# A change to a kernel

A Trainium2 kernel in Tile for eight cores. Each change is traced through the code before it is run; then its result is given, and at the end why.

## The inputs

From the reference program:

~~~python
kernel_name = 'mk_cond_resid_d1_seqx_r2_6301cc'
_drawn_inputs = setup_float32
def setup_float32(seed: int=0):
    np.random.seed(seed)
    _w = jnp.asarray
    def _rec_inputs():
        import jax
        import jax.numpy as jnp
        _rk = jax.random.key(0)
        x = -0.0002928 + 1 * jax.random.normal(jax.random.fold_in(_rk, 1), (8, 512, 512), jnp.float32)
        _lenS = 512 - jax.random.randint(jax.random.fold_in(_rk, 7), (8,), 0, max(1, 512 // 4) + 1, jnp.int32)
        _lenS2 = 512 - jax.random.randint(jax.random.fold_in(_rk, 8), (8,), 0, max(1, 512 // 4) + 1, jnp.int32)
        cond_1024 = 0.0061147 + 1.02565 * jax.random.normal(jax.random.fold_in(_rk, 11), (8, 512), jnp.float32)
        return (x, cond_1024)
    x, cond_1024 = _rec_inputs()
    def _L0_cond_setup():
        import jax, jax.numpy as jnp
        import numpy as np
        D_MODEL = 512
        NUM_HEADS = 16
        HEAD_DIM = D_MODEL // NUM_HEADS
        def _split_heads(t):
            B, S, _ = t.shape
            return t.reshape(B, S, NUM_HEADS, HEAD_DIM).transpose(0, 2, 1, 3)
        key = jax.random.key(0)
        ks = jax.random.split(key, 8)
        B, S = (4, 512)
        scale = 1.0 / np.sqrt(D_MODEL)
        return {'x': jax.random.normal(ks[0], (B, S, D_MODEL), jnp.float32), 'tokens': jax.random.normal(ks[1], (B, 1, D_MODEL), jnp.float32), 'Wq': jax.random.normal(ks[2], (D_MODEL, D_MODEL), jnp.float32) * scale, 'bq': jnp.zeros((D_MODEL,), jnp.float32), 'Wk': jax.random.normal(ks[3], (D_MODEL, D_MODEL), jnp.float32) * scale, 'bk': jnp.zeros((D_MODEL,), jnp.float32), 'Wv': jax.random.normal(ks[4], (D_MODEL, D_MODEL), jnp.float32) * scale, 'bv': jnp.zeros((D_MODEL,), jnp.float32)}
    _L0_cond_all = _L0_cond_setup()
    _L0_cond_in = {k: v for k, v in _L0_cond_all.items() if k in ('Wq', 'bq', 'Wk', 'bk', 'Wv', 'bv')}
    del _L0_cond_all
    return {'x': x, 'cond_1024': cond_1024, 'L0_cond_Wq': _L0_cond_in['Wq'], 'L0_cond_bq': _L0_cond_in['bq'], 'L0_cond_Wk': _L0_cond_in['Wk'], 'L0_cond_bk': _L0_cond_in['bk'], 'L0_cond_Wv': _L0_cond_in['Wv'], 'L0_cond_bv': _L0_cond_in['bv']}
def setup_float32(seed=0):
    import zlib
    import numpy as np
    out = dict(_drawn_inputs(seed))
    spreads = {'L0_cond_bq': (0.0, 0.38), 'L0_cond_bk': (0.0, 0.8), 'L0_cond_bv': (0.0, 0.1)}
    factors = {}
    for name, (base, spread) in spreads.items():
        noise = np.random.default_rng([zlib.crc32(name.encode()), seed]).standard_normal(out[name].shape)
        drawn = base * np.exp(spread * noise) if base else spread * noise
        out[name] = jnp.asarray(drawn.astype(out[name].dtype))
    for name, factor in factors.items():
        out[name] = (out[name] * factor).astype(out[name].dtype)
    return out
def setup_inputs():
    return {k: jnp.asarray(v).astype(jnp.bfloat16) for k, v in setup_float32(0).items()}
~~~

## The kernel

This version passes the check below.

~~~python
import math
import concourse.bass as bass
from concourse import mybir
from concourse.libnrt import (
    PhysicalAddress,
    get_dma_mask_from_physical,
    logical_to_physical_core_id,
)
from concourse.masks import make_identity
BF = mybir.dt.bfloat16
F32 = mybir.dt.float32
ACT = mybir.ActivationFunctionType
ALU = mybir.AluOpType
ENG = mybir.EngineType
R = 8
S = 512
D = 512
H = 16
HD = 32
P = 128
NT = S // P
NG = 4
ARMS = 128
C2 = 2 * P
def input_shard_spec():
    return {}
def _peer(arm, rank):
    lg = arm.logical - arm.logical % 8 + rank
    phys = logical_to_physical_core_id(lg, node_id_4=arm.node_id_4, trn_type="TRN2")
    return PhysicalAddress.from_phys(phys, node_id=arm.node_id_4)
def _mask(arm, src, dst):
    return get_dma_mask_from_physical(_peer(arm, src).phys, _peer(arm, dst).phys)
def kernel(tc, ins, outs):
    nc = tc.nc
    x, cond = ins["x"], ins["cond_1024"]
    wq, wk, wv = ins["L0_cond_Wq"], ins["L0_cond_Wk"], ins["L0_cond_Wv"]
    bq, bv = ins["L0_cond_bq"], ins["L0_cond_bv"]
    ov = outs[0][:, :, :].rearrange("r (t p) d -> p t r d", p=P)
    scale = 1.0 / math.sqrt(HD)
    with (
        tc.sbuf_pool(name="const", bufs=1) as const,
        tc.sbuf_pool(name="work", bufs=3) as work,
        tc.sbuf_pool(name="probs", bufs=20) as probs,
        tc.psum_pool(name="ps_s", bufs=3) as ps_s,
        tc.psum_pool(name="ps_m", bufs=2) as ps_m,
    ):
        recv_a = [const.tile([P, R, 2, C2], BF, name=f"recv_a{k}") for k in range(2)]
        recv_b = [const.tile([P, R, C2], BF, name=f"recv_b{k}") for k in range(NT)]
        xT = [const.tile([P, NT, S // 2], BF, name=f"xT{k}") for k in range(2)]
        w0T = [const.tile([P, NT, P], BF, name=f"w0T{k}") for k in range(2)]
        wqT = const.tile([P, NT, D - P], BF, name="wqT")
        wkT = const.tile([P, NT, D - P], BF, name="wkT")
        wvT = const.tile([P, NT, D], BF, name="wvT")
        w0 = const.tile([P, 2, D], BF, name="w0")
        xs = const.tile([P, NT, D], BF, name="xs")
        bvb = const.tile([P, D], BF, name="bvb")
        xb = const.tile([P, NT, D], F32, name="xb")
        tT = const.tile([P, NT], BF, name="tT")
        bqT = const.tile([P, NT], BF, name="bqT")
        vsb = [const.tile([P, NT, H // 2, HD + 1], BF, name=f"vsb{c}") for c in range(2)]
        ident = const.tile([P, P], BF, name="ident")
        junk = const.tile([P, S], BF, name="junk")
        dummy = const.tile([P, 1], F32, name="dummy")
        def piece_a(q):
            return recv_a[q // 2][:, 0, q % 2]
        h = S // 2
        with tc.manual_schedule(engines={ENG.SP, ENG.Pool}):
            nc.sync.dma_start(w0[:, 1], wk[0:P, :])
            nc.gpsimd.dma_start(w0[:, 0], wq[0:P, :])
            for arm in tc.SwitchCoreId([ENG.SP, ENG.Pool], n=ARMS):
                me = arm.logical % R
                nc.sync.dma_start_transpose(xT[0][:], x[me, 0:h])
                nc.sync.dma_start_transpose(xT[1][:], x[me, h:])
                nc.gpsimd.dma_start(
                    tT[:], cond[me].rearrange("(t p) -> p t", p=P), allow_slow_non_contiguous=True
                )
            nc.gpsimd.dma_start(bqT[:], bq[:].rearrange("(t p) -> p t", p=P), allow_slow_non_contiguous=True)
            nc.sync.dma_start_transpose(wkT[:], wk[P:D, :])
            nc.sync.dma_start_transpose(wqT[:], wq[P:D, :])
            nc.sync.dma_start_transpose(wvT[:], wv[:, :])
            for arm in tc.SwitchCoreId([ENG.SP], n=ARMS):
                nc.sync.dma_start(xs[:], x[arm.logical % R].rearrange("(t p) d -> p t d", p=P))
            nc.sync.dma_start(bvb[:], bv[:].partition_broadcast(P))
        nc.vector.memset(junk[:], 0.0)
        nc.vector.memset(dummy[:], 0.0)
        make_identity(nc, ident[:])
        nc.scalar.activation(dummy[:], dummy[:], ACT.Exp)
        for c in range(2):
            nc.gpsimd.memset(vsb[c][:, :, :, HD : HD + 1], 1.0)
        for t in range(NT):
            nc.gpsimd.tensor_tensor(xb[:, t], xs[:, t], bvb[:], op=ALU.add)
        qT = [[const.tile([P, h], BF, name=f"qT{g}_{k}") for k in range(2)] for g in range(NG)]
        kT = [[const.tile([P, h], BF, name=f"kT{g}_{k}") for k in range(2)] for g in range(NG)]
        pts = {}
        def w_cols(n, g):
            if g == 0:
                return w0T[n]
            return (wqT, wkT)[n][:, :, (g - 1) * P : g * P]
        def proj(n, g, k):
            w = w_cols(n, g)
            ps = ps_m.tile([P, h], F32, name="ps", tag="m")
            for kt in range(NT):
                nc.tensor.matmul(ps[:], w[:, kt], xT[k][:, kt], start=kt == 0, stop=kt == NT - 1)
            if n:
                if g == 0 and k == 0:
                    nc.scalar.copy(kT[g][k][:], ps[:])
                else:
                    nc.vector.tensor_copy(kT[g][k][:], ps[:])
            else:
                nc.vector.tensor_scalar(qT[g][k][:], ps[:], qb[:, g : g + 1], None, op0=ALU.add)
        def proj_k(g):
            for k in range(2):
                proj(1, g, k)
        def proj_q(g):
            for k in range(2):
                proj(0, g, k)
        def bias_q(g0, g1):
            if g0 == 0:
                pb = ps_s.tile([P, 2, NT, P], F32, name="s")[:, 0, 0]
            else:
                pb = ps_m.tile([P, NG], F32, name="pb", tag="m")
            for g in range(g0, g1):
                w = w_cols(0, g)
                for kt in range(NT):
                    nc.tensor.matmul(pb[:, g : g + 1], w[:, kt], tT[:, kt : kt + 1], start=kt == 0, stop=kt == NT - 1)
            nc.vector.scalar_tensor_tensor(
                qb[:, g0:g1], bqT[:, g0:g1], 2.0, pb[:, g0:g1], op0=ALU.mult, op1=ALU.add
            )
        def proj_v(t, c):
            cs = slice(c * C2, (c + 1) * C2)
            ts = slice((t % 2) * P, (t % 2 + 1) * P)
            pv = ps_m.tile([P, C2], F32, name="pv", tag="m")
            for kt in range(NT):
                nc.tensor.matmul(pv[:], xT[t // 2][:, kt, ts], wvT[:, kt, cs], start=kt == 0, stop=kt == NT - 1)
            nc.vector.tensor_copy(vsb[c][:, t, :, 0:HD], pv[:].rearrange("p (h d) -> p h d", d=HD))
        def score_mms(i, s, kts):
            g, q = divmod(i, NT)
            for kt in kts:
                for hh in range(4):
                    r = slice(hh * HD, (hh + 1) * HD)
                    nc.tensor.matmul(
                        s[hh // 2][:, hh % 2, kt],
                        kT[g][kt // 2][r, (kt % 2) * P : (kt % 2 + 1) * P],
                        qT[g][q // 2][r, (q % 2) * P : (q % 2 + 1) * P],
                        start=True,
                        stop=True,
                        skip_group_check=True,
                    )
        def score_tiles(i):
            pts[i] = [probs.tile([P, 2, NT, P], BF, name="pt") for _ in range(2)]
            return [ps_s.tile([P, 2, NT, P], F32, name="s") for _ in range(2)]
        def scores(i):
            s = score_tiles(i)
            score_mms(i, s, range(NT))
            for j in range(2):
                nc.scalar.activation(pts[i][j][:], s[j][:], ACT.Exp, scale=scale)
        def weigh(i):
            g, q = divmod(i, NT)
            acc = ps_m.tile([P, 4, HD + 1], F32, name="acc", tag="m")
            for hh in range(4):
                for kt in range(NT):
                    nc.tensor.matmul(
                        acc[:, hh],
                        pts[i][hh // 2][:, hh % 2, kt],
                        vsb[g // 2][:, kt, 4 * (g % 2) + hh],
                        start=kt == 0,
                        stop=kt == NT - 1,
                        skip_group_check=True,
                    )
            rec = work.tile([P, 4, 1], F32, name="rec")
            nc.vector.reciprocal(rec[:], acc[:, :, HD : HD + 1])
            tmp = work.tile([P, 4, HD], F32, name="tmp")
            nc.vector.tensor_tensor(tmp[:], acc[:, :, 0:HD], rec[:].broadcast_to([P, 4, HD]), op=ALU.mult)
            dst = piece_a(q) if g < 2 else recv_b[q][:, 0]
            nc.vector.tensor_tensor(
                dst[:, (g % 2) * P : (g % 2 + 1) * P],
                tmp[:].rearrange("p h d -> p (h d)"),
                xb[:, q, g * P : (g + 1) * P],
                op=ALU.add,
            )
        qb = const.tile([P, NG], F32, name="qb")
        with tc.collective(replica_groups=[list(range(R))], shared_outs=[t[:] for t in recv_a + recv_b], sems=7) as cc:
            done = cc.sems[6]
            def exchange(slot, mine, slots, whole, stores):
                for arm in tc.SwitchCoreId([ENG.Pool, ENG.SP], n=ARMS):
                    me = arm.logical % R
                    if me:
                        to = _peer(arm, 0)
                        cc.remote_dma(
                            slots(me),
                            mine,
                            remote_sem=cc.sems[slot],
                            pid=to.pnc,
                            routing_id=to.rid,
                            dma_engine_mask=_mask(arm, me, 0),
                            local_sem=done,
                        )
                        cc.wait_inc(
                            done,
                            bin(_mask(arm, me, 0)).count("1"),
                            acquire_for_writing=[mine],
                            block_collective=slot == 5,
                        )
                    else:
                        if slot == 0:
                            cc.wait_entry_barrier(synchronizes=[t[:] for t in recv_a + recv_b])
                        n = sum(bin(_mask(arm, r, 0)).count("1") for r in range(1, R))
                        cc.wait_inc(cc.sems[slot], n, acquire=[whole])
                        for dst, src in stores:
                            nc.sync.dma_start(dst, src)
            def send_a(k):
                exchange(
                    k,
                    recv_a[k][:, 0].rearrange("p t c -> p (t c)"),
                    lambda r: recv_a[k][:, r].rearrange("p t c -> p (t c)"),
                    recv_a[k][:],
                    [(ov[:, 2 * k + t, :, 0:C2], recv_a[k][:, :, t]) for t in range(2)],
                )
            def send_b(q):
                exchange(2 + q, recv_b[q][:, 0], lambda r: recv_b[q][:, r], recv_b[q][:], [(ov[:, q, :, C2:D], recv_b[q][:])])
            with tc.manual_schedule(engines={ENG.PE, ENG.Activation}):
                warm = ps_m.tile([P, S], F32, name="warm", tag="m")
                def spin(n):
                    for _ in range(n):
                        nc.tensor.matmul(warm[:], junk[:, 0:P], junk[:], start=True, stop=True)
                spin(5)
                for n in (1, 0):
                    tp = ps_s.tile([P, 2, NT, P], BF, name="s")
                    for kt in range(NT):
                        nc.tensor.transpose(tp[:, 0, kt], w0[:, n, kt * P : (kt + 1) * P], ident[:])
                    nc.vector.tensor_copy(w0T[n][:], tp[:, 0])
                    spin(1)
                proj(1, 0, 0)
                bias_q(0, 1)
                proj(0, 0, 0)
                s0 = score_tiles(0)
                score_mms(0, s0, range(2))
                for j in range(2):
                    nc.scalar.activation(pts[0][j][:, :, 0:2], s0[j][:, :, 0:2], ACT.Exp, scale=scale)
                proj(1, 0, 1)
                score_mms(0, s0, range(2, NT))
                for j in range(2):
                    nc.scalar.activation(pts[0][j][:, :, 2:], s0[j][:, :, 2:], ACT.Exp, scale=scale)
                proj(0, 0, 1)
                plan = {
                    0: [(proj_k, 1)],
                    1: [(bias_q, 1, NG), (proj_q, 1)],
                    2: [(proj_v, 0, 0), (proj_v, 1, 0)],
                    3: [(proj_v, 2, 0), (proj_v, 3, 0)],
                    4: [(weigh, 0), (weigh, 1), (weigh, 2)],
                    5: [(proj_k, 2), (weigh, 3)],
                    6: [(proj_q, 2)],
                    7: [(weigh, 4), (weigh, 5), (send_a, 0), (weigh, 6)],
                    8: [(weigh, 7), (send_a, 1), (proj_v, 0, 1)],
                    9: [(proj_k, 3), (proj_v, 1, 1)],
                    10: [(proj_q, 3)],
                    11: [(proj_v, 2, 1), (proj_v, 3, 1), (weigh, 8)],
                    12: [(weigh, 9), (weigh, 10)],
                    13: [(weigh, 12), (send_b, 0), (weigh, 11)],
                    14: [(weigh, 13), (send_b, 1)],
                    15: [(weigh, 14), (send_b, 2), (weigh, 15), (send_b, 3)],
                }
                for w in range(NG * NT):
                    if w + 1 < NG * NT:
                        scores(w + 1)
                    for f, *a in plan[w]:
                        f(*a)
~~~

## The check

Each version is built for the chip and then run in the instruction-level simulator with its race detector on. The run must end, and the outputs must be finite and agree with the reference within bounds. A version can fail by a data race, a semaphore race, a deadlock, NaN or inf, wrong values, a read of memory that it has not written, or a refusal by the build. The simulator fills memory that was never written with NaN and refuses most reads of bytes that still belong to an earlier tile. Tile gives a tile its slot at its first write; tiles of one tag take their slots in the order in which the code first writes them, while other ready work may be reordered; a deadlock over slots is found when the kernel is built. The race detector takes semaphore waits and drains, with what follows from them, as order. Queue order serves between TensorE's matmuls and transposes, except in the row-tile case below; on another engine it does not order a compute instruction's write after an earlier compute instruction's read, whatever the distance. It also counts as data races, when nothing orders them, two engines on one PSUM bank and 32-partition quadrant, reads included; two matmuls from different row tiles of one tiling mode into one bank and quadrant; and two Pool instructions in which different Q7 cores both read or both write the same 16 partitions, the cores being counted from each operand's start partition. A wait on an engine's compute instruction covers its earlier compute instructions. Most reads of SBUF or PSUM bytes last written under another tensor's name are refused, padding included.

## Change 1, to the kernel above

~~~diff
--- before.py
+++ after.py
@@ -66,7 +66,8 @@
         h = S // 2
         with tc.manual_schedule(engines={ENG.SP, ENG.Pool}):
             nc.sync.dma_start(w0[:, 1], wk[0:P, :])
-            nc.gpsimd.dma_start(w0[:, 0], wq[0:P, :])
+            nc.scalar.dma_start(w0[:, 0], wq[0:P, :])
+            make_identity(nc, ident[:])
             for arm in tc.SwitchCoreId([ENG.SP, ENG.Pool], n=ARMS):
                 me = arm.logical % R
                 nc.sync.dma_start_transpose(xT[0][:], x[me, 0:h])
@@ -83,7 +84,6 @@
             nc.sync.dma_start(bvb[:], bv[:].partition_broadcast(P))
         nc.vector.memset(junk[:], 0.0)
         nc.vector.memset(dummy[:], 0.0)
-        make_identity(nc, ident[:])
         nc.scalar.activation(dummy[:], dummy[:], ACT.Exp)
         for c in range(2):
             nc.gpsimd.memset(vsb[c][:, :, :, HD : HD + 1], 1.0)
@@ -96,18 +96,18 @@
             if g == 0:
                 return w0T[n]
             return (wqT, wkT)[n][:, :, (g - 1) * P : g * P]
-        def proj(n, g, k):
+        def proj(n, g, k, lo=0, hi=h):
             w = w_cols(n, g)
-            ps = ps_m.tile([P, h], F32, name="ps", tag="m")
+            ps = ps_m.tile([P, hi - lo], F32, name="ps", tag="m")
             for kt in range(NT):
-                nc.tensor.matmul(ps[:], w[:, kt], xT[k][:, kt], start=kt == 0, stop=kt == NT - 1)
+                nc.tensor.matmul(ps[:], w[:, kt], xT[k][:, kt, lo:hi], start=kt == 0, stop=kt == NT - 1)
             if n:
                 if g == 0 and k == 0:
                     nc.scalar.copy(kT[g][k][:], ps[:])
                 else:
                     nc.vector.tensor_copy(kT[g][k][:], ps[:])
             else:
-                nc.vector.tensor_scalar(qT[g][k][:], ps[:], qb[:, g : g + 1], None, op0=ALU.add)
+                nc.vector.tensor_scalar(qT[g][k][:, lo:hi], ps[:], qb[:, g : g + 1], None, op0=ALU.add)
         def proj_k(g):
             for k in range(2):
                 proj(1, g, k)
@@ -229,15 +229,16 @@
                     for kt in range(NT):
                         nc.tensor.transpose(tp[:, 0, kt], w0[:, n, kt * P : (kt + 1) * P], ident[:])
                     nc.vector.tensor_copy(w0T[n][:], tp[:, 0])
-                    spin(1)
+                spin(1)
                 proj(1, 0, 0)
                 bias_q(0, 1)
-                proj(0, 0, 0)
+                proj(0, 0, 0, 0, P)
                 s0 = score_tiles(0)
                 score_mms(0, s0, range(2))
                 for j in range(2):
                     nc.scalar.activation(pts[0][j][:, :, 0:2], s0[j][:, :, 0:2], ACT.Exp, scale=scale)
                 proj(1, 0, 1)
+                proj(0, 0, 0, P, h)
                 score_mms(0, s0, range(2, NT))
                 for j in range(2):
                     nc.scalar.activation(pts[0][j][:, :, 2:], s0[j][:, :, 2:], ACT.Exp, scale=scale)
~~~

### Trace

1. The diff, hunk by hunk.
   - The `w0[:, 0]` load moves from the Pool queue to the ACT queue, and `make_identity` moves into the SP/Pool manual block, ahead of the first `SwitchCoreId`.
   - The old `make_identity` line after the memsets is removed.
   - `proj` gains `lo=0, hi=h`; its PSUM tile becomes `[P, hi - lo]`, its moving operand `xT[k][:, kt, lo:hi]` and its Q output `qT[g][k][:, lo:hi]`.
   - `spin(1)` is dedented, so it runs once after both transposes instead of after each.
   - `proj(0, 0, 0)` is split into columns 0:128 before `score_mms(0, s0, range(2))` and 128:256 after `proj(1, 0, 1)`.

2. Is the ACT DMA legal? `nc.scalar.dma_start(w0[:, 0], wq[0:P, :])` is a plain [128, 512] copy. `setup_inputs` casts every input to bf16 and `w0` is BF, so there is no cast. The Trainium skill's DMA page allows plain DMAs from ACT by HWDGE and restricts only cast and accumulate to GpSimd. It is no transpose, so the SP transposes remain the only crossbar stream, and the page says a transpose next to ordinary DMAs needs nothing.

3. Who orders that load before its reader? The reader is `nc.tensor.transpose(tp[:, 0, kt], w0[:, n, ...], ident[:])` at n=0. The DMA is traced earlier on the same tile, so a read-after-write edge with a full-count wait results. The other writer, `w0[:, 1]` on SP, fills bytes 1024 to 2047 of each partition; this one fills 0 to 1023. They do not overlap.

4. Could the ACT queue now deadlock? ACT is not in `engines={ENG.SP, ENG.Pool}`, so the DMA is placed by readiness, and it has no predecessor. The later manual ACT sequence begins with `nc.scalar.copy(kT[g][k][:], ps[:])` for K(0,0), which needs PE's `proj(1, 0, 0)`. That follows the n=0 transposes in PE order, and they need the DMA. The copy therefore depends on the DMA, and the scheduler cannot put it first. The dummy `Exp` depends only on a DVE memset.

5. Is `ident` written before PE reads it? `make_identity(nc, ident[:])` now comes earlier in the trace, after `ident = const.tile(...)`, with the same operand. Its body is not printed. It needs no other input, so whichever engines it uses, none waits on PE. On Pool its neighbours are nothing before it and the switch with the `tT` DMA after it; `tT` and `ident` are separate tiles in a `bufs=1` pool. The later Pool work (`vsb` memsets, `xb` adds) touches other tiles too. The moved instructions take their waits from Tile in either place, since manual scheduling fixes the issue order; how the builder treats the helper inside that block rests on its unseen body.

6. Does the new signature evaluate? `h = S // 2` stands before the SP/Pool block, thus before `def proj(..., hi=h)`, giving 256. Calls without bounds build `[P, 256]` tiles as before. For n=1 the copy into `kT[g][k][:]` is always 256 wide, because no K call passes bounds. The Q pieces are `ps` [128, 128], output `qT[0][0][:, 0:128]` or `[:, 128:256]`, and moving operand `xT[0][:, kt, 0:128]` or `[128:256]`: shapes agree, with 512 B per partition in one 2 KiB bank. `tensor_scalar` has one PSUM input and the [P, 1] scalar `qb`, legal on DVE.

7. Is each half of `qT[0][0]` written before use? `score_mms(0, ...)` has g=0, q=0, so it reads `qT[0][0][r, 0:128]`, written by the first piece. With kt 0 and 1 it reads `kT[0][0]`, written by the ACT copy. With kt 2 and 3 it reads `kT[0][1]`, produced by `proj(1, 0, 1)`. `scores(1)` has q=1 and reads columns 128:256. It is first called in the `plan` loop at w=0, after `proj(0, 0, 0, P, h)`. Tiles 2 and 3 read `qT[0][1]` from `proj(0, 0, 1)`. Every column has a writer earlier in trace order.

8. Can the second DVE write race with PE still reading columns 0:128? The ranges are bytes 0 to 255 against 256 to 511. Should tracking be per tile instead, the write waits for the kt 0 and 1 scores, which precede it on PE, and the kt 2 and 3 scores wait for it. Those edges run forward, so no cycle appears.

9. Tag `m` slots, two of one bank each. `warm` takes slot 0 at `spin(5)` and holds it through the single later spin; K(0,0) takes slot 1; the first Q piece takes slot 0 once `warm` has ended; K(0,1) needs slot 1 after the ACT copy; the second Q piece needs slot 0 after the first `tensor_scalar`; Q(0,1) needs slot 1 after the DVE copy of K(0,1). The ACT copy stands first in ACT's manual order, and the DVE evictions need only finished matmuls and `qb`, made by `bias_q(0, 1)`. No tile waits for a later one. The extra allocation flips later slot parity; in the plan each `m` tile is evicted by DVE alone and is then free, so parity carries no constraint. `weigh` evictions may wait for `xb`, which comes from Pool after loads that do not depend on PE.

10. Tag `s`, three slots of two banks (2·4·128·4 = 4096 B). `tp` takes 0, then 1; `pb` takes 2; `s0` takes 0 and 1 after the DVE copies; tile 1 of the loop takes 2, then waits for an `s0` exp. This sequence is unchanged. Total PSUM stays 6 + 2 = 8 banks.

11. Row tiles: in `s[hh // 2][:, hh % 2, kt]` each `hh` has its own 2048 B bank, so four row tiles write four banks. The inserted Q piece is a K=128 matmul into an `m` bank, away from them. The ACT exp on `s0[j][:, :, 0:2]` and the later kt 2 and 3 scores share banks; the tracker serialises ACT against PE there, and more PE work now sits between.

12. Removed spin: `warm` is never read, and `spin(1)` between transposes protected no data. n=0 transposes write the second `tp` slot, while DVE reads the first: different banks. Accumulation groups are each contiguous in their own bank, opened by `start=kt == 0`.

13. Weighing: the riskiest new access is `scores(1)` reading the late half of `qT[0][0]`, closed by `proj(0, 0, 0, P, h)` standing before the `plan` loop. The remaining doubt is the unseen helper inside the manual block. No failing step was found, so the forecast is a pass.

Verdict before the run: it passes the check (chance of passing: 88 in 100).

### Result

The version passed the check.

## Why change 1 passed

A near version read memory that it had not written, or went out of bounds:

~~~text
concourse.bass_interp.WorkerFailure: Worker process crashed during simulation: 1 (exit code 1), 2 (exit code 1), 3 (exit code 1), 4 (exit code 1), 5 (exit code 1), 6 (exit code 1), 7 (exit code 1), 8 (exit code 1)
Worker 1 raised RuntimeError: Attempt to read data for sbuf tensor qb_686 (id: 46) accessed memory that's uninitialized
(The other workers' errors are in this exception's `raised`, and on stderr.)
~~~

From that version to this one:

~~~diff
--- before.py
+++ after.py
@@ -232,6 +232,6 @@
                 spin(1)
                 proj(1, 0, 0)
+                bias_q(0, 1)
                 proj(0, 0, 0, 0, P)
-                bias_q(0, 1)
                 s0 = score_tiles(0)
                 score_mms(0, s0, range(2))
~~~

The easiest place to break is the early Q piece. `proj(0, 0, 0, 0, P)` ends with `nc.vector.tensor_scalar(qT[g][k][:, lo:hi], ps[:], qb[:, g : g + 1], None, op0=ALU.add)`, so it reads column 0 of `qb`. That column's only writer is the `scalar_tensor_tensor` at the end of `bias_q(0, 1)`.

Tile derives its read-after-write waits from the order in which accesses are traced. A read traced before the write has nothing to wait for; the later write merely waits for the read. In this version `bias_q(0, 1)` stands before `proj(0, 0, 0, 0, P)`, so the read is ordered behind the write.

The near version has these two lines the other way round, and they are its only difference. Its run stops with `sbuf tensor qb_686` "accessed memory that's uninitialized" in worker 1; all eight workers crash, but the errors of the other seven are not printed. The message names the buffer but not the instruction; that diff leaves only this read as the cause.

The other half, `proj(0, 0, 0, P, h)`, comes later still, after the same writer and before `scores(1)`, the first reader of columns 128 to 255 of `qT[0][0]`. The rest holds as traced: `w0[:, 0]` has its own bytes, and the `m` tiles are released by evictions that wait for nothing later.

On a chip. No chip run of this version is shown, and a pass in the simulator leaves that open.

The trace in hindsight. One clause of step 12 is false: not every accumulation group has a bank of its own. The four groups of `weigh` share the bank of `acc`, the three of `bias_q(1, NG)` share `pb`, and the four `kt` blocks of a head's scores share one bank. They are safe because each group is finished before the next one in its bank opens, so the forecast does not suffer. The other steps hold. Steps 7 and 9 carry the forecast: each half of `qT[0][0]` has an earlier writer, and the evictions wait for no later tile. The line that the near run singles out gets only a clause in step 9, "`qb`, made by `bias_q(0, 1)`", without stating that it precedes the first read; step 13 ranks a different access as riskiest. Step 5 rests on the unseen body of `make_identity` inside the manual block, and its claim that the helper needs no other input is a guess. The pass settles that the build accepts it there and that `ident` is written before PE reads it in the simulator.

To carry over. When a projection is split and part of it moved earlier, check for every operand of its eviction, the bias column included, that the writer is traced before that part; Tile adds no wait for a writer that comes later in the code.
